# A change to a kernel

A Trainium2 kernel in Tile for eight cores. Each change is traced through the code before it is run; then its result is given, and at the end why.

## The inputs

From the reference program:

~~~python
kernel_name = 'mk_flamingo_gated_d1_seqx_r8_4a3276'
~~~

The reference program's inputs, by name, type and shape, before any split over the cores:

~~~text
x: bfloat16 [8, 128, 256]
ctx_2048: bfloat16 [8, 128, 256]
g_xattn: bfloat16 [1]
g_ffn: bfloat16 [1]
L0_xattn_wq: bfloat16 [256, 256]
L0_xattn_bq: bfloat16 [256]
L0_xattn_wkv: bfloat16 [512, 256]
L0_xattn_bkv: bfloat16 [512]
L0_xattn_wp: bfloat16 [256, 256]
L0_xattn_bp: bfloat16 [256]
L0_ffn_gate_weight: bfloat16 [64, 256]
L0_ffn_Wg: bfloat16 [64, 176, 256]
L0_ffn_Wu: bfloat16 [64, 176, 256]
L0_ffn_Wd: bfloat16 [64, 256, 176]
L0_ffn_Sg: bfloat16 [352, 256]
L0_ffn_Su: bfloat16 [352, 256]
L0_ffn_Sd: bfloat16 [256, 352]
~~~

## The kernel

This version passes the check below.

~~~python
from contextlib import ExitStack
import concourse.bass as bass
from concourse import mybir
ACT = mybir.ActivationFunctionType
ALU = mybir.AluOpType
AX = mybir.AxisListType
F32 = mybir.dt.float32
BF = mybir.dt.bfloat16
MAGIC = 12582912.0
PIECES = ((0, 4), (2, 6), (1, 5), (3,), (7,))
STORES = (((0,), 0, 4), ((1,), 2, 4), ((2,), 1, 4), ((3, 4), 3, 4))
NQ = len(PIECES)
GROUPS = [list(range(8))]
ALL = ("core_a", "core_b", "hbm")
def input_shard_spec():
    return {
        "x": (ALL, None, None),
        "ctx_2048": (ALL, None, None),
        "L0_ffn_Wg": (ALL, None, None),
        "L0_ffn_Wu": (ALL, None, None),
        "L0_ffn_Wd": (ALL, None, None),
    }
def kernel(tc, ins, outs):
    with ExitStack() as es:
        _body(es, tc, ins, outs)
def _body(es, tc, ins, outs):
    nc = tc.nc
    V, S, G, T = nc.vector, nc.scalar, nc.gpsimd, nc.tensor
    cp = es.enter_context(tc.tile_pool(name="cp", bufs=1))
    wk = es.enter_context(tc.tile_pool(name="wk", bufs=3))
    pA = es.enter_context(tc.tile_pool(name="pA", bufs=4, space=bass.MemoryType.PSUM))
    pB = es.enter_context(tc.tile_pool(name="pB", bufs=2, space=bass.MemoryType.PSUM))
    pC = es.enter_context(tc.tile_pool(name="pC", bufs=2, space=bass.MemoryType.PSUM))
    ET = mybir.EngineType
    es.enter_context(tc.manual_schedule(engines={ET.PE, ET.Activation, ET.DVE, ET.Pool}))
    def bank(pool, dt=F32):
        return pool.tile([128, 512 if dt == F32 else 1024], dt, tag="bank", name="bank")
    def sb(shape, dt, name):
        return cp.tile(shape, dt, name=name)
    def flat(ap):
        return ap.rearrange("p a b -> p (a b)")
    xall = [sb([128, 8, 128], BF, f"xall{k}") for k in range(2)]
    gall = sb([128, 8, 8], BF, "gall")
    tgr_all = sb([128, 8, 1], F32, "tgr_all")
    yr = [sb([128, len(cs), 256], BF, f"yr{q}") for q, cs in enumerate(PIECES)]
    fall = {}
    stored = [sb([128, 8 // step, 256], BF, f"stored{i}") for i, (_, _, step) in enumerate(STORES)]
    for (qs, r0, step), t in zip(STORES, stored):
        for q in qs:
            cs = [(c - r0) // step for c in PIECES[q]]
            fall[q] = t[:, cs[0] : cs[-1] + 1 : max(cs[-1] - cs[0], 1)]
    def exchange(out, in_, acquire=None, **kw):
        nonlocal cc, slots
        sem = next(slots)
        inc = cc.remote_dma_broadcast_einops(out, in_, remote_sem=sem, **kw)
        cc.wait_inc(sem, inc, acquire=[out if acquire is None else acquire])
    ALLGATHER = dict(repeat="R p f -> S p R f")
    ALLTOALL = dict(rearrange="R p S f -> S p R f")
    ROWS_TO_OWNER = dict(rearrange="R (S t) c f -> S (R t) c f", sizes=dict(t=16))
    ROWS_TO_ALL = dict(repeat="R (t c) f -> S (R t) c f", sizes=dict(t=16))
    x_sb = sb([128, 256], BF, "x_sb")
    nc.sync.dma_start(x_sb[:], ins["x"][0])
    ctx_sb = sb([128, 256], BF, "ctx_sb")
    wq_sb = sb([128, 2, 256], BF, "wq_sb")
    nc.scalar.dma_start(wq_sb[:], ins["L0_xattn_wq"].rearrange("(t p) h -> p t h", p=128))
    nc.sync.dma_start(ctx_sb[:], ins["ctx_2048"][0])
    wkv_sb = sb([128, 4, 256], BF, "wkv_sb")
    wkv_r = ins["L0_xattn_wkv"].rearrange("(t p) h -> p t h", p=128)
    nc.scalar.dma_start(wkv_sb[:, 0:2], wkv_r[:, 0:2])
    nc.sync.dma_start(wkv_sb[:, 2:4], wkv_r[:, 2:4])
    S.preload_act_table_set("natural_log_exp_and_others")
    bkv_b = sb([128, 512], BF, "bkv_b")
    nc.sync.dma_start(bkv_b[:], ins["L0_xattn_bkv"][:].unsqueeze(0).broadcast_to([128, 512]))
    wp_sb = sb([128, 2, 256], BF, "wp_sb")
    nc.sync.dma_start(wp_sb[:], ins["L0_xattn_wp"].rearrange("(t p) h -> p t h", p=128))
    bp_b = sb([128, 256], BF, "bp_b")
    nc.sync.dma_start(bp_b[:], ins["L0_xattn_bp"][:].unsqueeze(0).broadcast_to([128, 256]))
    gate_sb = sb([64, 256], BF, "gate_sb")
    sg_sb = sb([88, 4, 256], BF, "sg_sb")
    su_sb = sb([88, 4, 256], BF, "su_sb")
    sd_sb = sb([128, 2, 352], BF, "sd_sb")
    nc.sync.dma_start(sg_sb[:], ins["L0_ffn_Sg"].rearrange("(t p) h -> p t h", p=88))
    nc.sync.dma_start(su_sb[:], ins["L0_ffn_Su"].rearrange("(t p) h -> p t h", p=88))
    nc.sync.dma_start(sd_sb[:], ins["L0_ffn_Sd"].rearrange("(t p) m -> p t m", p=128))
    wT = {n: sb([128, 2, 1408], BF, "wT" + n) for n in "gu"}
    wdT = [sb([128, 1, 2048], BF, f"wdT{b}") for b in range(2)]
    for n in "gu":
        nc.sync.dma_start_transpose(out=wT[n][:], in_=ins["L0_ffn_W" + n].rearrange("e m h -> (e m) h"))
    wd_r = ins["L0_ffn_Wd"].rearrange("e h m -> (e h) m")
    for b in range(2):
        nc.sync.dma_start_transpose(out=wdT[b][:], in_=wd_r[:, 48 * b : 48 * b + 128])
    ident = sb([128, 128], BF, "ident")
    tri0 = sb([128, 128], BF, "tri0")
    tri = sb([128, 128], BF, "tri")
    G.memset(ident[:], 1.0)
    G.affine_select(out=ident[:], in_=ident[:], compare_op=ALU.is_equal, fill=0.0, base=0,
                    pattern=[[-1, 128]], channel_multiplier=1)
    bq_sb = sb([128, 2], BF, "bq_sb")
    nc.gpsimd.dma_start(bq_sb[:], ins["L0_xattn_bq"].rearrange("(t p) -> p t", p=128))
    gg = sb([128, 2], BF, "gg")
    nc.gpsimd.dma_start(gg[:, 0:1], ins["g_xattn"][:].unsqueeze(0).broadcast_to([128, 1]))
    nc.gpsimd.dma_start(gg[:, 1:2], ins["g_ffn"][:].unsqueeze(0).broadcast_to([128, 1]))
    nc.gpsimd.dma_start(gate_sb[:], ins["L0_ffn_gate_weight"][:, :])
    iota = sb([128, 96], BF, "iota")
    identf = sb([128, 128], F32, "identf")
    hbuf = [sb([128, 2, 128], BF, f"hbuf{i}") for i in range(3)]
    def pool_constants():
        G.iota(iota[:], pattern=[[1, 96]], base=1, channel_multiplier=0, allow_small_or_imprecise_dtypes=True)
        G.memset(tri0[:], 1.0)
        G.affine_select(out=tri0[:], in_=tri0[:], compare_op=ALU.is_gt, fill=0.0, base=0,
                        pattern=[[1, 128]], channel_multiplier=-1)
        G.tensor_scalar(tri[:], ident[:], -1024.0, None, ALU.mult)
        G.tensor_tensor(tri[:], tri[:], tri0[:], ALU.add)
    ones = sb([128, 128], BF, "ones")
    V.memset(ones[:], 1.0)
    avg = sb([128, 128], BF, "avg")
    V.memset(avg[:], 1.0 / 128.0)
    hm = sb([128, 2], F32, "hm")
    V.memset(hm[:, 0:1], 0.0)
    V.memset(hm[:, 1:2], 1.0)
    for g in range(4):
        V.memset(hm[32 * g : 32 * g + 16, 0:1], 1.0)
        V.memset(hm[32 * g : 32 * g + 16, 1:2], 0.0)
    msk = sb([128, 9, 8], BF, "msk")
    V.memset(msk[:, 8], 0.0)
    cm = sb([128, 8, 2], F32, "cm")
    V.memset(cm[:, :, 0], 95.0)
    off = sb([128, 9, 8], BF, "off")
    V.memset(off[:], 1024.0)
    V.memset(off[0:1], 1152.0)
    V.memset(off[:, 8], 0.0)
    eps = sb([128, 1], F32, "eps")
    V.memset(eps[:], 1e-5)
    ln127 = sb([128, 1], F32, "ln127")
    V.memset(ln127[:], -4.844187086458591)
    mg = sb([128, 2], F32, "mg")
    V.memset(mg[:, 0:1], MAGIC)
    V.memset(mg[:, 1:2], -MAGIC)
    vaug = sb([128, 16, 17], BF, "vaug")
    V.memset(vaug[:], 1.0)
    def w_amax(w, name):
        a = sb([128, 2], F32, name + "_amax")
        V.tensor_reduce(a[:], w[:], AX.X, ALU.max, apply_absolute_value=True)
        return a
    def w_scales(a, name):
        s = sb([128, 2], F32, name + "_s")
        V.tensor_scalar(s[:], a[:], 1.0 / 127.0, 1e-8, ALU.mult, ALU.max)
        inv = sb([128, 2], F32, name + "_inv")
        V.reciprocal(inv[:], s[:])
        return s, inv
    def evac(dst, src, eng):
        if eng is S:
            S.activation(dst, src, ACT.Copy)
        else:
            V.tensor_copy(dst, src)
    def warm(n, w=512, ps=None):
        ps = bank(pA) if ps is None else ps
        for _ in range(n):
            T.matmul(ps[:, 0:w], lhsT=ones[:], rhs=ones[:].unsqueeze(1).broadcast_to([128, w // 128, 128]), start=True, stop=True)
    def transposes(ps, blocks):
        for o, src in blocks:
            p, w = src.shape
            T.transpose(ps[0:w, o : o + p], src, ident[0:p, 0:p])
    spot = sb([128, 135], BF, "spot")
    V.memset(spot[:], 0.0)
    warm(6)
    st = sb([128, 6], F32, "st")
    V.bn_stats(st[:], x_sb[:])
    mv = sb([128, 2], F32, "mv")
    V.bn_aggr(mv[:], st[:])
    rstd = sb([128, 1], F32, "rstd")
    S.activation(rstd[:], mv[:, 1:2], ACT.Ln, bias=eps[:])
    S.activation(rstd[:], rstd[:], ACT.Exp, scale=-0.5, bias=ln127[:])
    xm = sb([128, 256], F32, "xm")
    G.tensor_scalar(xm[:], x_sb[:], -1.0, mv[:, 0:1], ALU.mult, ALU.add)
    psct = bank(pC, BF)
    for k in range(2):
        T.transpose(psct[:, k * 128 : (k + 1) * 128], ctx_sb[:, k * 128 : (k + 1) * 128], ident[:])
    pswk = bank(pB, BF)
    transposes(pswk, [((k * 2 + c) * 128, wkv_sb[:, c, k * 128 : (k + 1) * 128]) for k in range(2) for c in range(2)])
    pswv = bank(pB, BF)
    transposes(pswv, [((k * 2 + c) * 128, wkv_sb[:, 2 + c, k * 128 : (k + 1) * 128]) for k in range(2) for c in range(2)])
    warm(2, 256)
    wq_amax = w_amax(wq_sb, "wq")
    amax = sb([128, 1], F32, "amax1")
    V.tensor_reduce(amax[:], xm[:], AX.X, ALU.max, apply_absolute_value=True)
    s_wq = sb([128, 2], F32, "s_wq")
    V.tensor_scalar(s_wq[:], wq_amax[:], 1.0 / 127.0, 1e-8, ALU.mult, ALU.max)
    s1 = sb([128, 1], F32, "s1")
    V.tensor_scalar(s1[:], amax[:], rstd[:], 1e-8, ALU.mult, ALU.max)
    inv_wq = sb([128, 2], F32, "inv_wq")
    V.reciprocal(inv_wq[:], s_wq[:])
    inv1 = sb([128, 1], F32, "inv1")
    V.reciprocal(inv1[:], s1[:])
    s_wq4 = sb([128, 2], F32, "s_wq4")
    V.tensor_scalar(s_wq4[:], s_wq[:], 0.25, None, ALU.mult)
    k1 = sb([128, 1], F32, "k1")
    V.tensor_scalar(k1[:], inv1[:], rstd[:], -127.0, ALU.mult, ALU.mult)
    wq_t = sb([128, 2, 256], F32, "wq_t")
    wqi = sb([128, 2, 256], BF, "wqi")
    ctxT = sb([128, 2, 128], BF, "ctxT")
    wkT = sb([128, 2, 256], BF, "wkT")
    S.activation(flat(ctxT[:]), psct[:, 0:256], ACT.Copy)
    for c in range(2):
        G.tensor_scalar(wq_t[:, c], wq_sb[:, c], inv_wq[:, c : c + 1], MAGIC, ALU.mult, ALU.add)
    S.activation(flat(wkT[:]), pswk[:, 0:512], ACT.Copy)
    bpT = sb([128, 2], BF, "bpT")
    nc.gpsimd.dma_start(bpT[:], ins["L0_xattn_bp"].rearrange("(t p) -> p t", p=128))
    G.tensor_copy(identf[:], ident[:])
    pool_constants()
    xt = sb([128, 256], F32, "xt")
    V.tensor_scalar(xt[:], xm[:], k1[:], MAGIC, ALU.mult, ALU.add)
    V.tensor_scalar(wqi[:, 0], wq_t[:, 0], MAGIC, None, ALU.subtract)
    bq4 = sb([128, 2], F32, "bq4")
    V.tensor_scalar(bq4[:], bq_sb[:], 0.25, None, ALU.mult)
    xdq = sb([128, 256], BF, "xdq")
    V.tensor_scalar(xdq[:], xt[:], MAGIC, s1[:], ALU.subtract, ALU.mult)
    V.tensor_scalar(wqi[:, 1], wq_t[:, 1], MAGIC, None, ALU.subtract)
    psk = [bank(pA), bank(pA)]
    def keys(i):
        for c in range(2):
            for k in range(2):
                T.matmul(psk[i][:, c * 128 : (c + 1) * 128], lhsT=wkT[:, k, c * 128 : (c + 1) * 128], rhs=ctxT[:, k, :],
                         start=(k == 0), stop=False)
            T.matmul(psk[i][:, c * 128 : (c + 1) * 128], lhsT=bkv_b[:, c * 128 : (c + 1) * 128], rhs=avg[:],
                     start=False, stop=True)
    wqT = sb([128, 2, 256], BF, "wqT")
    keys(0)
    keys(1)
    psxd = bank(pB, BF)
    for k in range(2):
        T.transpose(psxd[:, k * 128 : (k + 1) * 128], xdq[:, k * 128 : (k + 1) * 128], ident[:])
    pswq = [bank(pC, BF), bank(pC, BF)]
    for c in range(2):
        for k in range(2):
            T.transpose(pswq[k][:, c * 128 : (c + 1) * 128], wqi[:, c, k * 128 : (k + 1) * 128], ident[:])
    k2 = sb([128, 2, 2, 128], BF, "k2")
    psk_v = [t[:, 0:256].rearrange("p (c f) -> p c f", c=2) for t in psk]
    xdqT = sb([128, 2, 128], BF, "xdqT")
    S.activation(k2[:, :, 1], psk_v[1], ACT.Copy, scale=hm[:, 1:2])
    V.tensor_scalar(k2[:, :, 0], psk_v[0], hm[:, 0:1], None, ALU.mult)
    V.tensor_copy(flat(xdqT[:]), psxd[:, 0:256])
    S.activation(wqT[:, 0], pswq[0][:, 0:256], ACT.Copy)
    V.tensor_copy(wqT[:, 1], pswq[1][:, 0:256])
    tg = sb([128, 2], F32, "tg")
    S.activation(tg[:], gg[:], ACT.Exp, scale=2.0)
    psq = [bank(pA), bank(pA)]
    for c in range(2):
        for k in range(2):
            T.matmul(psq[c][:, 0:128], lhsT=wqT[:, k, c * 128 : (c + 1) * 128], rhs=xdqT[:, k, :], start=(k == 0), stop=(k == 1))
    qT = [sb([128, 128], BF, f"qT{c}") for c in range(2)]
    V.tensor_scalar(qT[0][:], psq[0][:, 0:128], s_wq4[:, 0:1], bq4[:, 0:1], ALU.mult, ALU.add)
    S.activation(qT[1][:], psq[1][:, 0:128], ACT.Identity, scale=s_wq4[:, 1:2], bias=bq4[:, 1:2])
    wvT = sb([128, 2, 256], BF, "wvT")
    S.activation(flat(wvT[:]), pswv[:, 0:512], ACT.Copy)
    warm(4, 256)
    wp_amax = w_amax(wp_sb, "wp")
    pss = [None] * 4
    pst = [None] * 4
    negmax = sb([128, 4, 4], BF, "negmax")
    pT = sb([128, 4, 4, 128], BF, "pT")
    for g in range(4):
        pss[g] = bank(pA)
        for c in range(2):
            sl = slice(32 * g, 32 * g + 32)
            T.matmul(pss[g][:, c * 256 : (c + 1) * 256], lhsT=qT[c][sl, :], rhs=k2[sl, c].rearrange("p r f -> p (r f)"),
                     start=True, stop=True)
    psv = bank(pB)
    def scores_t(g, pool):
        pst[g] = bank(pool)
        sl = slice(32 * g, 32 * g + 32)
        for i in range(4):
            c, r = i // 2, i % 2
            T.matmul(pst[g][:, i * 128 : (i + 1) * 128], lhsT=k2[sl, c, r, :], rhs=qT[c][sl, :], start=(i == 0), stop=False)
    scores_t(0, pC)
    scores_t(1, pC)
    scores_t(2, pB)
    def rowmax(g, eng=V):
        eng.tensor_reduce(negmax[:, g], pss[g][:, :].rearrange("p (a b) -> p a b", b=128), AX.X, ALU.max, negate=True)
    def exps(g):
        for i in range(4):
            T.matmul(pst[g][:, i * 128 : (i + 1) * 128], lhsT=negmax[:, g, i : i + 1].broadcast_to([128, 128]), rhs=ident[:],
                     start=False, stop=(i == 3))
        S.activation(pT[:, g].rearrange("p a b -> p (a b)"), pst[g][:, :], ACT.Exp)
    def pv(pso, g):
        for i in range(4):
            h = 8 * (i // 2) + 2 * g + i % 2
            T.matmul(pso[:, h * 17 : (h + 1) * 17], lhsT=pT[:, g, i, :], rhs=vaug[:, h, :], start=True, stop=True)
    den = sb([128, 4], F32, "den")
    inv = sb([128, 4], F32, "inv")
    s_wp, inv_wp = den[:, 0:2], inv[:, 0:2]
    wp_t = sb([128, 2, 256], F32, "wp_t")
    wpi = sb([128, 2, 256], F32, "wpi")
    gsum = sb([64, 1], F32, "gsum")
    gc = sb([64, 256], F32, "gc")
    S.activation(gc[:], gate_sb[:], ACT.Copy, scale=1.0 / 256.0, accum_out=gsum[:])
    S.activation(gc[:], gate_sb[:], ACT.Identity, scale=-1.0, bias=gsum[:])
    G.tensor_scalar(den[:, 2:4], tg[:], 1.0, 1.0, ALU.mult, ALU.add)
    G.tensor_scalar(s_wp, wp_amax[:], 1.0 / 127.0, 1e-8, ALU.mult, ALU.max)
    for t in hbuf:
        G.memset(t[:], 0.0)
    for k in range(2):
        T.matmul(psv[:, 0:256], lhsT=ctxT[:, k, :], rhs=wvT[:, k, :], start=(k == 0), stop=False)
    T.matmul(psv[:, 0:256], lhsT=ident[:], rhs=bkv_b[:, 256:512], start=False, stop=True)
    S.activation(vaug[:, :, 0:16], psv[:, 0:256].rearrange("p (h d) -> p h d", d=16), ACT.Copy)
    rowmax(0)
    exps(0)
    rowmax(1)
    V.reciprocal(inv[:], den[:])
    G.tensor_scalar(tg[:], inv[:, 2:4], -2.0, 1.0, ALU.mult, ALU.add)
    for c in range(2):
        G.tensor_scalar(wp_t[:, c], wp_sb[:, c], inv_wp[:, c : c + 1], MAGIC, ALU.mult, ALU.add)
    bpf = sb([128, 2], F32, "bpf")
    bpg = sb([128, 2, 2], BF, "bpg")
    G.tensor_scalar(bpf[:], bpT[:], tg[:, 0:1], 1.0, ALU.mult, ALU.mult)
    G.tensor_copy(bpg[:, 0], bpf[:])
    G.tensor_tensor(bpg[:, 1], bpf[:], bpg[:, 0], ALU.subtract)
    c1 = ExitStack()
    cc = c1.enter_context(tc.collective(replica_groups=GROUPS, shared_outs=[xall[0][:], xall[1][:], gall[:], tgr_all[:]], sems=4))
    slots = iter(cc.sems)
    exps(1)
    scores_t(3, pA)
    rowmax(2)
    exps(2)
    wC = sb([128, 2, 8, 128], BF, "wC")
    for i, n in enumerate("gu"):
        G.tensor_copy(wC[:, :, :, i * 64 : i * 64 + 64], wT[n][:].rearrange("p k (e m) -> p k e m", e=8)[:, :, :, 112:176])
    psg = bank(pB)
    for k in range(2):
        T.transpose(psg[:, k * 64 : (k + 1) * 64], gc[:, k * 128 : (k + 1) * 128], identf[0:64, 0:64])
    rowmax(3)
    exps(3)
    psoA = bank(pA)
    pv(psoA, 0)
    pv(psoA, 1)
    pv(psoA, 2)
    psxt = bank(pB, BF)
    for k in range(2):
        T.transpose(psxt[:, k * 128 : (k + 1) * 128], x_sb[:, k * 128 : (k + 1) * 128], ident[:])
    xT = sb([128, 2, 128], BF, "xT")
    for c in range(2):
        V.tensor_scalar(wpi[:, c], wp_t[:, c], MAGIC, s_wp[:, c : c + 1], ALU.subtract, ALU.mult)
    xb = sb([128, 256], F32, "xb")
    V.scalar_tensor_tensor(out=xb[:], in0=bp_b[:], scalar=tg[:, 0:1], in1=x_sb[:], op0=ALU.mult, op1=ALU.add)
    gateT = sb([128, 2, 64], F32, "gateT")
    S.activation(flat(gateT[:]), psg[:, 0:128], ACT.Copy, scale=-1.0)
    S.activation(flat(xT[:]), psxt[:, 0:256], ACT.Copy)
    gate2 = sb([128, 2, 2, 64], BF, "gate2")
    S.activation(gate2[:, :, 0], gateT[:], ACT.Copy)
    pswp = bank(pC)
    def wp_transpose(c):
        for k in range(2):
            T.transpose(pswp[:, (k * 2 + c) * 128 : (k * 2 + c + 1) * 128], wpi[:, c, k * 128 : (k + 1) * 128], identf[:])
    wp_transpose(0)
    psoB = bank(pA)
    pv(psoB, 3)
    wp_transpose(1)
    wpT = sb([128, 2, 256], BF, "wpT")
    S.activation(flat(wpT[:]), pswp[:, :], ACT.Copy)
    psw2 = bank(pC)
    for k in range(2):
        for t in range(2):
            T.matmul(psw2[:, k * 64 : (k + 1) * 64], lhsT=wpi[:, t, k * 128 : (k + 1) * 128], rhs=gateT[:, t],
                     start=(t == 0), stop=(t == 1))
    w2 = sb([128, 2, 2, 64], BF, "w2")
    psw2_v = psw2[:, 0:128].rearrange("p (k e) -> p k e", k=2)
    S.activation(w2[:, :, 0], psw2_v, ACT.Copy)
    wbank = bank(pA)
    swT = {n: sb([128, 2, 352], BF, "swT" + n) for n in "gu"}
    UNITS = (0, 128, 224)
    sdT = sb([128, 3, 256], BF, "sdT")
    def prep_s(n, w):
        ps = bank(pB, BF)
        transposes(ps, [(k * 352 + t * 88, w[:, t, k * 128 : (k + 1) * 128]) for k in range(2) for t in range(4)])
        evac(flat(swT[n][:]), ps[:, 0:704], S)
    prep_s("g", sg_sb)
    prep_s("u", su_sb)
    rs = sb([128, 2, 8], F32, "rs")
    o_sb = sb([128, 2, 8, 16], F32, "o_sb")
    so = sb([128, 2], F32, "so")
    def recip(pso, q0, q1):
        o_v = pso[:, 0:272].rearrange("p (c q d) -> p c q d", c=2, d=17)
        V.reciprocal(rs[:, :, q0:q1].unsqueeze(3), o_v[:, :, q0:q1, 16:17])
    def normalise(pso, q0, q1):
        o_v = pso[:, 0:272].rearrange("p (c q d) -> p c q d", c=2, d=17)
        V.tensor_tensor(o_sb[:, :, q0:q1], o_v[:, :, q0:q1, 0:16],
                        rs[:, :, q0:q1].unsqueeze(3).broadcast_to([128, 2, q1 - q0, 16]), ALU.mult)
    def absmax(q0, q1, i):
        V.tensor_reduce(so[:, i : i + 1], o_sb[:, :, q0:q1], AX.XYZ, ALU.max, apply_absolute_value=True)
    recip(psoA, 0, 6)
    normalise(psoA, 0, 6)
    recip(psoB, 6, 8)
    absmax(0, 6, 0)
    normalise(psoB, 6, 8)
    V.tensor_scalar(so[:, 0:1], so[:, 0:1], 1e-8 * 127.0, None, ALU.max)
    absmax(6, 8, 1)
    V.tensor_scalar(so[:, 0:1], so[:, 0:1], so[:, 1:2], 1.0 / 127.0, ALU.max, ALU.mult)
    invo = sb([128, 1], F32, "invo")
    V.reciprocal(invo[:], so[:, 0:1])
    sotg = sb([128, 1], F32, "sotg")
    V.tensor_tensor(sotg[:], so[:, 0:1], tg[:, 0:1], ALU.mult)
    ot = sb([128, 256], F32, "ot")
    V.tensor_scalar(ot[:], o_sb[:].rearrange("p c q d -> p (c q d)"), invo[:], MAGIC, ALU.mult, ALU.add)
    psot = bank(pC)
    for k in range(2):
        T.transpose(psot[:, k * 128 : (k + 1) * 128], ot[:, k * 128 : (k + 1) * 128], identf[:])
    psxg = bank(pB)
    odqT = sb([128, 2, 128], BF, "odqT")
    V.tensor_tensor(gate2[:, :, 1], gateT[:], gate2[:, :, 0], ALU.subtract)
    V.tensor_tensor(w2[:, :, 1], psw2_v, w2[:, :, 0], ALU.subtract)
    V.tensor_scalar(flat(odqT[:]), psot[:, 0:256], MAGIC, None, ALU.subtract)
    terms = [(xT[:, k], gate2[:, k, i]) for k in range(2) for i in range(2)]
    terms += [(bpg[:, a, k : k + 1].broadcast_to([128, 128]), gate2[:, k, i]) for k in range(2) for a, i in ((0, 0), (0, 1), (1, 0))]
    for n, (src, rhs) in enumerate(terms):
        T.matmul(psxg[:, 0:64], lhsT=src, rhs=rhs, start=(n == 0), stop=(n == len(terms) - 1))
    xg = sb([128, 64], F32, "xg")
    V.tensor_copy(xg[:], psxg[:, 0:64])
    psx = bank(pA)
    for k in range(2):
        T.matmul(psx[:, 0:256], lhsT=odqT[:, k, :], rhs=wpT[:, k, :], start=(k == 0), stop=(k == 1))
    psl = bank(pA)
    for k in range(2):
        for i in range(2):
            T.matmul(psl[:, 0:64], lhsT=odqT[:, k, :], rhs=w2[:, k, i], start=(k == 0 and i == 0), stop=(k == 1 and i == 1))
    psd = bank(pA, BF)
    transposes(psd, [(t * 256 + c * 128, sd_sb[:, c, u : u + 128]) for t, u in enumerate(UNITS) for c in range(2)])
    warm(5, 512, wbank)
    x1 = sb([128, 256], F32, "x1")
    V.scalar_tensor_tensor(out=x1[:], in0=psx[:, 0:256], scalar=sotg[:], in1=xb[:], op0=ALU.mult, op1=ALU.add)
    lgs = sb([128, 64], F32, "lgs")
    V.scalar_tensor_tensor(out=lgs[:], in0=psl[:, 0:64], scalar=sotg[:], in1=xg[:], op0=ALU.mult, op1=ALU.add)
    st2 = sb([128, 6], F32, "st2")
    V.bn_stats(st2[:], x1[:])
    lg = lgs[:].rearrange("p (a b) -> p a b", b=8)
    gm = sb([128, 8], F32, "gm")
    V.tensor_reduce(gm[:], lg, AX.X, ALU.max)
    mv2 = sb([128, 2], F32, "mv2")
    V.bn_aggr(mv2[:], st2[:])
    rstd2 = sb([128, 1], F32, "rstd2")
    S.activation(rstd2[:], mv2[:, 1:2], ACT.Ln, bias=eps[:])
    S.activation(rstd2[:], rstd2[:], ACT.Exp, scale=-0.5)
    g8 = sb([128, 8], F32, "g8")
    V.max(g8[:], gm[:])
    pen = sb([128, 8], F32, "pen")
    V.tensor_scalar(pen[:], gm[:], g8[:, 2:3], -1e30, ALU.is_lt, ALU.mult)
    lgm = sb([128, 64], F32, "lgm")
    V.tensor_scalar(lgm[:], lgs[:], g8[:, 0:1], None, ALU.subtract)
    tmp = sb([128, 8, 8], F32, "tmp")
    V.tensor_tensor(tmp[:], lg, pen[:].unsqueeze(2).broadcast_to([128, 8, 8]), ALU.add)
    nb = sb([128, 1], F32, "nb")
    V.tensor_scalar(nb[:], mv2[:, 0:1], rstd2[:], -1.0, ALU.mult, ALU.mult)
    E = sb([128, 64], F32, "E")
    esum = sb([128, 1], F32, "esum")
    S.activation(E[:], lgm[:], ACT.Exp, scale=rstd2[:], accum_out=esum[:])
    xnb = sb([128, 256], BF, "xnb")
    S.activation(xnb[:], x1[:], ACT.Identity, scale=rstd2[:], bias=nb[:])
    S.preload_act_table_set("silu_and_others")
    t8 = sb([128, 8], F32, "t8")
    V.max(t8[:], flat(tmp[:]))
    top = sb([128, 64], F32, "top")
    V.tensor_scalar(top[:], flat(tmp[:]), t8[:, 5:6], None, ALU.is_ge)
    gw = sb([128, 8, 8], BF, "gw")
    V.scalar_tensor_tensor(out=flat(gw[:]), in0=E[:], scalar=1e-30, in1=top[:], op0=ALU.max, op1=ALU.mult)
    tgr = sb([128, 1], F32, "tgr")
    V.reciprocal(tgr[:], esum[:])
    V.tensor_tensor(tgr[:], tgr[:], tg[:, 1:2], ALU.mult)
    exchange(gall[:], gw[:], **ALLTOALL)
    for k in range(2):
        exchange(xall[k][:], xnb[:, k * 128 : (k + 1) * 128], **ALLGATHER)
    psxn = bank(pC, BF)
    for k in range(2):
        T.transpose(psxn[:, k * 128 : (k + 1) * 128], xnb[:, k * 128 : (k + 1) * 128], ident[:])
    xnTb = sb([128, 2, 128], BF, "xnTb")
    V.tensor_copy(flat(xnTb[:]), psxn[:, 0:256])
    exchange(tgr_all[:], tgr[:], **ALLGATHER)
    c1.close()
    V.tensor_scalar(flat(msk[:, 0:8]), flat(gall[:]), 0.0, None, ALU.is_gt)
    psg = bank(pB)
    psu = bank(pB)
    def shared_up(ps, n, t):
        for k in range(2):
            T.matmul(ps[:, t * 128 : (t + 1) * 128], lhsT=swT[n][:, k, UNITS[t] : UNITS[t] + 128], rhs=xnTb[:, k, :],
                     start=(k == 0), stop=(k == 1))
    evac(flat(sdT[:]), psd[:, 0:768], S)
    for t in range(2):
        shared_up(psg, "g", t)
    wb = sb([128, 2, 4, 8, 2], BF, "wb")
    wn = sb([128, 2, 4, 8], F32, "wn")
    wv = gall[:].rearrange("p j (h e) -> p h e j", h=2)
    psp = bank(pC)
    T.matmul(psp[:, 0:72], lhsT=avg[:], rhs=flat(off[:]), start=True, stop=False)
    T.matmul(psp[:, 0:72], lhsT=tri[:], rhs=flat(msk[:]), start=False, stop=False)
    for i in range(8):
        n = 8 - i
        T.matmul(psp[:, (i + 1) * 8 : 72].rearrange("p (a b) -> p a b", b=8), lhsT=ones[:],
                 rhs=msk[:, i, :].unsqueeze(1).broadcast_to([128, n, 8]), start=False, stop=(i == 7))
    psp_v = psp[:, 0:64].rearrange("p (j h e) -> p h e j", h=2, e=4)
    shared_up(psg, "g", 2)
    for t in range(3):
        shared_up(psu, "u", t)
    hs_g = sb([128, 384], BF, "hs_g")
    S.activation(hs_g[:], psg[:, 0:384], ACT.Silu)
    hs = sb([128, 3, 128], BF, "hs")
    lb = sb([128, 2, 4, 8, 2], BF, "lb")
    nn = sb([128, 2, 4, 8], F32, "nn")
    def labels(hf):
        V.tensor_copy(lb[:, hf], psp_v[:, hf].unsqueeze(3).broadcast_to([128, 4, 8, 2]))
    sel = sb([128, 2, 3, 8, 128], BF, "sel")
    selw = sb([128, 2, 3, 8, 128], BF, "selw")
    def px(ap):
        return ap.rearrange("p j (s two) -> p j s two", two=2)
    def row(a, b):
        return iota[:, a:b].rearrange("p (s two) -> p s two", two=2).unsqueeze(1).broadcast_to([128, 8, (b - a) // 2, 2])
    def dup(t, hf, e, n):
        return t[:, hf, e].unsqueeze(2).broadcast_to([128, 8, n, 2])
    def build(hf, e, j0=0, j1=8):
        if e < 3:
            V.tensor_tensor(px(sel[:, hf, e, j0:j1, 0:94]), row(0, 94)[:, j0:j1], dup(lb, hf, e, 47)[:, j0:j1], ALU.is_equal)
        else:
            for t in range(3):
                a, b = 96, 128 if t < 2 else 126
                V.tensor_tensor(px(sel[:, hf, t, :, a:b]), row(32 * t, 32 * t + b - a), dup(lb, hf, 3, (b - a) // 2), ALU.is_equal)
            V.tensor_tensor(sel[:, hf, 2, :, 126:128], nn[:, hf, 3].unsqueeze(2).broadcast_to([128, 8, 2]),
                            cm[:, hf * 4 + 3].unsqueeze(1).broadcast_to([128, 8, 2]), ALU.is_equal)
    def last(hf):
        V.tensor_tensor(sel[:, hf, :, :, 94:96], psp_v[:, hf, 0:3].unsqueeze(3).broadcast_to([128, 3, 8, 2]),
                        cm[:, hf * 4 : hf * 4 + 3].unsqueeze(2).broadcast_to([128, 3, 8, 2]), ALU.is_equal)
    selT = sb([128, 2, 3, 8, 128], BF, "selT")
    def weigh(hf, t):
        V.tensor_tensor(px(selw[:, hf, t, :, 0:96]), px(sel[:, hf, t, :, 0:96]), dup(wb, hf, t, 48), ALU.mult)
        G.tensor_tensor(px(selw[:, hf, t, :, 96:128]), px(sel[:, hf, t, :, 96:128]), dup(wb, hf, 3, 16), ALU.mult)
    def share(hf, t):
        for e, c in ((t, 95),) + ((3, 127),) * (t == 2):
            V.scalar_tensor_tensor(out=selw[:, hf, t, :, c], in0=nn[:, hf, e], scalar=96.0, in1=wb[:, hf, e, :, 0],
                                   op0=ALU.is_ge, op1=ALU.mult)
        nc.sync.dma_start_transpose(out=selT[:, hf, t], in_=selw[:, hf, t].rearrange("p j s -> p (j s)"))
    xgT = sb([128, 2, 4, 2, 96], BF, "xgT")
    def gather(hf, e, eng):
        ps = bank(pA)
        for k, j in [(k, j) for a in (0, 4) for k in range(2) for j in range(a, a + 4)]:
                dst = ps[:, k * 96 : (k + 1) * 96]
                T.matmul(dst if e < 3 else dst.rearrange("p (t s) -> p t s", t=3), lhsT=xall[k][:, j, :],
                         rhs=sel[:, hf, e, j, 0:96] if e < 3 else sel[:, hf, :, j, 96:128],
                         start=(k == 0 and j == 0), stop=(k == 1 and j == 7))
        evac(flat(xgT[:, hf, e]), ps[:, 0:192], eng)
    oe = sb([128, 2, 3, 256], BF, "oe")
    psh, hh, hgs = {}, {}, {}
    def up(e):
        hf, e4 = e // 4, e % 4
        psh[e] = bank(pC)
        o = e * 176
        for i, w in enumerate((wT["g"][:, :, o : o + 128], wC[:, :, e], wT["u"][:, :, o : o + 128])):
            for k in range(2):
                T.matmul(psh[e][:, i * 96 : (i + 1) * 96], lhsT=w[:, k], rhs=xgT[:, hf, e4, k, :], start=(k == 0), stop=(k == 1))
        hg = wk.tile([128, 192], BF, name="hg", tag="hg")
        S.activation(hg[:], psh[e][:, 0:192], ACT.Silu)
        hgs[e] = hg
    def hidden(e):
        hh[e] = hbuf[e % 3]
        V.tensor_tensor(hh[e][0:112, 0, 0:96], psh[e][0:112, 192:288], hgs[e][0:112, 0:96], ALU.mult)
        V.tensor_tensor(hh[e][64:128, 1, 0:96], psh[e][64:128, 96:192], hgs[e][0:64, 96:192], ALU.mult)
    def down(e):
        hf, e4 = e // 4, e % 4
        pse = bank(pA)
        for m in range(2):
            T.matmul(pse[:, 0:256], lhsT=hh[e][:, m, :], rhs=wdT[m][:, 0, e * 256 : (e + 1) * 256], start=(m == 0), stop=(m == 1))
        if e4 < 3:
            S.activation(oe[0:96, hf, e4, :], pse[0:96, 0:256], ACT.Copy)
        else:
            for t in range(3):
                evac(oe[96:128, hf, t, :], pse[32 * t : 32 * t + 32, 0:256], S)
    for hf in range(2):
        G.tensor_tensor(wn[:, hf], wv[:, hf], tgr_all[:, :, 0].unsqueeze(1).broadcast_to([128, 4, 8]), ALU.mult)
        G.tensor_copy(wb[:].rearrange("p h e j two -> p (h e) j two")[:, 4 * hf : 4 * hf + 4],
                      wn[:, hf].unsqueeze(3).broadcast_to([128, 4, 8, 2]))
    labels(0)
    V.tensor_scalar(cm[:, :, 1], psp[:, 64:72], 96.0, None, ALU.max)
    build(0, 0, 0, 4)
    last(0)
    build(0, 0, 4, 8)
    gather(0, 0, S)
    build(0, 1)
    gather(0, 1, S)
    build(0, 2)
    up(0)
    gather(0, 2, S)
    labels(1)
    V.tensor_copy(nn[:], psp_v)
    build(0, 3)
    last(1)
    build(1, 0)
    hidden(0)
    up(1)
    gather(0, 3, S)
    hs_u = sb([128, 384], F32, "hs_u")
    S.activation(hs_u[:], psu[:, 0:384], ACT.Copy)
    G.memset(sdT[0:32, 2], 0.0)
    weigh(0, 0)
    share(0, 0)
    hidden(1)
    down(0)
    up(2)
    gather(1, 0, S)
    build(1, 1)
    weigh(0, 1)
    share(0, 1)
    hidden(2)
    down(1)
    up(3)
    gather(1, 1, S)
    G.tensor_tensor(flat(hs[:]), hs_u[:], hs_g[:], ALU.mult)
    build(1, 2)
    weigh(0, 2)
    share(0, 2)
    hidden(3)
    down(2)
    up(4)
    gather(1, 2, S)
    build(1, 3)
    weigh(1, 0)
    share(1, 0)
    hidden(4)
    down(3)
    up(5)
    gather(1, 3, S)
    weigh(1, 1)
    hidden(5)
    share(1, 1)
    down(4)
    up(6)
    weigh(1, 2)
    hidden(6)
    share(1, 2)
    down(5)
    up(7)
    pssh = bank(pB)
    for t in range(3):
        T.matmul(pssh[:, 0:256], lhsT=hs[:, t, :], rhs=sdT[:, t, :], start=(t == 0), stop=(t == 2))
    hidden(7)
    down(6)
    V.tensor_reduce(spot[:, 7::8], ident[:].rearrange("p (r t) -> p t r", r=8), AX.X, ALU.max)
    yp = [sb([128, len(cs), 256], BF, f"yp{q}") for q, cs in enumerate(PIECES)]
    psy = {}
    PARTS = [((pA, 0, 256, S),)] * 3 + [((pB, 0, 256, S),), ((pA, 0, 128, S), (pB, 128, 256, V))]
    def combine(q, hf):
        if hf == 0:
            psy[q] = [bank(p[0]) for p in PARTS[q]]
        for ps, (_, c0, c1, _) in zip(psy[q], PARTS[q]):
            w = c1 - c0
            for t in range(3):
                for i, c in enumerate(PIECES[q]):
                    T.matmul(ps[:, i * w : (i + 1) * w], lhsT=flat(selT[:, hf, t])[:, c::8], rhs=oe[:, hf, t, c0:c1],
                             start=(hf == 0 and t == 0 and i == 0), stop=(hf == 1 and t == 2 and i == len(PIECES[q]) - 1))
    def send(q):
        n = len(PIECES[q])
        for ps, (_, c0, c1, eng) in zip(psy[q], PARTS[q]):
            dst = flat(yp[q][:]) if n > 1 else yp[q][:, 0, c0:c1]
            evac(dst, ps[:, 0 : n * (c1 - c0)], eng)
        exchange(yr[q][:], yp[q][:], **ROWS_TO_OWNER)
    def rows(q):
        return slice(PIECES[q][0], None, 8 // len(PIECES[q]))
    FINAL = [((pC, 0, 256, V),), ((pC, 0, 256, V),), ((pA, 0, 256, V),), ((pB, 0, 256, S),), ((pA, 0, 128, S), (pA, 128, 256, V))]
    psf = {}
    def add_base(q):
        psf[q] = [bank(p[0]) for p in FINAL[q]]
        for ps, (_, c0, c1, _) in zip(psf[q], FINAL[q]):
            for i in range(2):
                T.matmul(ps[:, 0 : c1 - c0], lhsT=ident[:], rhs=base2[:, i, c0:c1], start=(i == 0), stop=False)
    def final(q):
        fin = sb([128, 256], BF, f"fin{q}")
        n = len(PIECES[q])
        added = q in psf
        if not added:
            psf[q] = [bank(FINAL[q][0][0])]
        for ps, (_, c0, c1, _) in zip(psf[q], FINAL[q]):
            for i, c in enumerate(PIECES[q]):
                T.matmul(ps[:, 0 : c1 - c0], lhsT=spot[:, 7 - c : 135 - c], rhs=yr[q][:, i, c0:c1],
                         start=(i == 0 and not added), stop=(i == n - 1))
        for ps, (_, c0, c1, eng) in zip(psf[q], FINAL[q]):
            if added:
                evac(fin[:, c0:c1], ps[:, 0 : c1 - c0], eng)
            else:
                V.tensor_tensor(fin[:], ps[:, 0:256], base[:], ALU.add)
        exchange(fall[q], fin[rows(q), :], **ROWS_TO_ALL)
    def store(i):
        _, r0, step = STORES[i]
        mine = outs[0].rearrange("r (t w) f -> (r t) w f", w=8)
        (nc.sync, nc.sync, nc.gpsimd, nc.sync)[i].dma_start(mine[:, r0::step, :], stored[i][:])
    combine(0, 0)
    down(7)
    combine(1, 0)
    behind = sb([128, 1], BF, "behind")
    G.tensor_copy(behind[96:128], oe[96:128, 1, 2, 0:1])
    cc = es.enter_context(tc.collective(replica_groups=GROUPS, shared_outs=[t[:] for t in yr + stored], sems=2 * NQ))
    slots = iter(cc.sems)
    combine(2, 0)
    combine(0, 1)
    combine(3, 0)
    base = sb([128, 256], F32, "base")
    V.scalar_tensor_tensor(out=base[:], in0=pssh[:, 0:256], scalar=tg[:, 1:2], in1=x1[:], op0=ALU.mult, op1=ALU.add)
    base2 = sb([128, 2, 256], BF, "base2")
    V.tensor_copy(base2[:, 0], base[:])
    V.tensor_tensor(base2[:, 1], base[:], base2[:, 0], ALU.subtract)
    send(0)
    combine(1, 1)
    send(1)
    combine(2, 1)
    send(2)
    combine(4, 0)
    combine(3, 1)
    send(3)
    combine(4, 1)
    send(4)
    final(0)
    final(1)
    add_base(3)
    final(2)
    add_base(4)
    store(0)
    store(1)
    final(3)
    final(4)
    store(2)
    store(3)
~~~

## The check

Each version is built for the chip and then run in the instruction-level simulator with its race detector on. The run must end, and the outputs must be finite and agree with the reference within bounds. A version can fail by a data race, a semaphore race, a deadlock, NaN or inf, wrong values, a read of memory that it has not written, or a refusal by the build. The simulator fills memory that was never written with NaN and refuses most reads of bytes that still belong to an earlier tile. Tile gives a tile its slot at its first write; tiles of one tag take their slots in the order in which the code first writes them, while other ready work may be reordered; a deadlock over slots is found when the kernel is built.

## Change 1, to the kernel above

~~~diff
--- before.py
+++ after.py
@@ -641,6 +641,8 @@
     V.tensor_reduce(spot[:, 7::8], ident[:].rearrange("p (r t) -> p t r", r=8), AX.X, ALU.max)
     yp = [sb([128, len(cs), 256], BF, f"yp{q}") for q, cs in enumerate(PIECES)]
     psy = {}
+    yred = sb([128, 256], BF, "yred")
+    V.memset(yred[:], 0.0)
     PARTS = [((pA, 0, 256, S),)] * 3 + [((pB, 0, 256, S),), ((pA, 0, 128, S), (pB, 128, 256, V))]
     def combine(q, hf):
         if hf == 0:
@@ -656,6 +658,11 @@
         for ps, (_, c0, c1, eng) in zip(psy[q], PARTS[q]):
             dst = flat(yp[q][:]) if n > 1 else yp[q][:, 0, c0:c1]
             evac(dst, ps[:, 0 : n * (c1 - c0)], eng)
+        if q == 4:
+            sem = next(slots)
+            inc = cc.remote_dma_broadcast_einops(yred[7::8], yp[q][:, 0], remote_sem=sem, reduce="R (S t) f -> S t f", op=ALU.add, sizes=dict(t=16))
+            cc.wait_inc(sem, inc, acquire=[yred[7::8]], acquire_for_writing=[yp[4][:]])
+            return
         exchange(yr[q][:], yp[q][:], **ROWS_TO_OWNER)
     def rows(q):
         return slice(PIECES[q][0], None, 8 // len(PIECES[q]))
@@ -668,6 +675,10 @@
                 T.matmul(ps[:, 0 : c1 - c0], lhsT=ident[:], rhs=base2[:, i, c0:c1], start=(i == 0), stop=False)
     def final(q):
         fin = sb([128, 256], BF, f"fin{q}")
+        if q == 4:
+            V.tensor_tensor(fin[:], yred[:], base[:], ALU.add)
+            exchange(fall[q][:], fin[rows(q), :], **ROWS_TO_ALL)
+            return
         n = len(PIECES[q])
         added = q in psf
         if not added:
@@ -691,11 +702,11 @@
     combine(1, 0)
     behind = sb([128, 1], BF, "behind")
     G.tensor_copy(behind[96:128], oe[96:128, 1, 2, 0:1])
-    cc = es.enter_context(tc.collective(replica_groups=GROUPS, shared_outs=[t[:] for t in yr + stored], sems=2 * NQ))
+    cc = es.enter_context(tc.collective(replica_groups=GROUPS, shared_ins=[yp[4][:]], shared_outs=[t[:] for t in yr + stored + [yred]], sems=2 * NQ))
     slots = iter(cc.sems)
     combine(2, 0)
+    combine(3, 0)
     combine(0, 1)
-    combine(3, 0)
     base = sb([128, 256], F32, "base")
     V.scalar_tensor_tensor(out=base[:], in0=pssh[:, 0:256], scalar=tg[:, 1:2], in1=x1[:], op0=ALU.mult, op1=ALU.add)
     base2 = sb([128, 2, 256], BF, "base2")
@@ -715,7 +726,6 @@
     final(1)
     add_base(3)
     final(2)
-    add_base(4)
     store(0)
     store(1)
     final(3)
~~~

### Trace

1. The hunks in order.
   - Hunk 1: new SBUF tile `yred` [128, 256] BF in `cp`, zeroed by `V.memset(yred[:], 0.0)`.
   - Hunk 2: `send(4)` no longer calls `exchange(yr[4], yp[4])`. It issues `remote_dma_broadcast_einops(yred[7::8], yp[q][:, 0], reduce="R (S t) f -> S t f", op=ALU.add)` and a `wait_inc` with `acquire` and `acquire_for_writing`.
   - Hunk 3: `final(4)` becomes one VectorE add of `yred` and `base`, then the row exchange.
   - Hunk 4: the second collective gains `shared_ins=[yp[4][:]]` and `yred` in `shared_outs`; `combine(3, 0)` moves before `combine(0, 1)`.
   - Hunk 5: `add_base(4)` is dropped, and with it two `pA` banks.

2. Rows and shapes. For q=4, `PIECES[4]` is `(7,)`, so `yp[4]` is [128, 1, 256] and `yp[4][:, 0]` is [128, 256]. The pattern `(S t)` with t=16 gives S=8, so owner S receives 16 rows. `yred[7::8]` names partitions 7, 15, ..., 127, which is 16 rows. The `lhsT` columns `flat(selT)[:, 7::8]` are (j, s//8) for tokens 8t+7, so row t of owner j is token 8t+7, which lands on partition 8t+7. The old `spot[:, 0:128]` placed the eight-core sum on the same partitions. The arithmetic target is right.

3. `final(4)`. Are all bytes of `yred` written before the full-tile read? The memset covers 128 partitions, and the reduction covers sixteen. The 112 others stay 0.0, so `fin` is finite everywhere. The add has two SBUF inputs, BF and F32, both starting at partition 0, which is legal on VectorE. `rows(4)` is `slice(7, None, 8)`, so only the sixteen useful rows leave. `base` holds x1 plus the gated shared part, so dropping `base2` for this piece loses nothing. `fall[4]` is `t[:, 1:2:1]`, and `[:]` on it keeps the shape. This closes.

4. Semaphores. `sems=2 * NQ` is 10. `send(0)` to `send(4)` take five and `final(0)` to `final(4)` take five, since `send(4)` still calls `next(slots)` once and `final(4)` goes through `exchange`. No slot is missing or reused.

5. PSUM order. The `pB` tag is written as `psg`, `psu`, `pssh`, `psy[3]`, then the second half of `psy[4]`, then `psf[3]`. With two slots, `psy[3]` takes the slot of `psu`, whose reader `S.activation(hs_u[:], psu...)` comes much earlier. `psy[4][1]` takes the slot of `pssh`, read by the `base` line, which precedes `combine(4, 0)`. `psf[3]` takes the slot of `psy[3]`, evacuated in `send(3)`. The move of `combine(3, 0)` allocates nothing in `pA`, and `combine(0, 1)` adds to a bank already open. Accumulation groups keep separate banks. No cycle appears. Dropping `add_base(4)` only shortens the `pA` sequence.

6. `yr[4]`. It remains in `shared_outs` but receives nothing and is read by nothing, since `final(4)` returns before the `spot` matmul. What the builder does with a shared output never acquired is not printed.

7. The life of `yp[4]`. `tc.collective(... shared_ins=[yp[4][:]] ...)` stands before `combine(2, 0)`. The first writes of `yp[4]` are in `send(4)`: ScalarE evacuates columns 0:128 and VectorE columns 128:256 after `combine(4, 1)`. Thus the tile is handed to the peers as an input several phases before any byte of it exists. The body of the collective is not printed, so the direction of the reducing transfer is left open, and both directions are taken.

8. Pull direction: does anything order a peer's write of its `yp[4]` before another core's read of it? If owner 0 gathers and adds the eight sources, it reads rows 0 to 15 of `yp[4]` on cores 0 to 7. Core 0's own reads follow core 0's own evacuations. For core 5, the only exchange of readiness printed is the opening of the collective, at which point `yp[4]` was unwritten. The sends 0 to 3 carry other tiles on other semaphores, and their waits name `yr[0]` to `yr[3]`. `wait_inc(sem, inc, acquire=[yred[7::8]], acquire_for_writing=[yp[4][:]])` comes after the transfer is issued, so it guards later uses and not the remote read. The evacuations themselves write a shared input before it has been taken back. No printed line orders core 5's evacuation before core 0's read.

9. Push direction: if each core R adds its sixteen rows into the owner's `yred`, eight accumulating transfers name the same bytes, 16 partitions of 512 bytes on each owner. The Trainium skill's page on DMA says that an accumulate reads its destination and writes it later with nothing holding the bytes between, and that another accumulate's write landing in the gap is lost; the earlier transfer's semaphore must be waited for. Here all eight share one phase with one `sem` and one wait for the total. Is there a turn-taking line between R=0 and R=1? None is printed. The zero fill is ordered, since the memset precedes the opening that lists `yred` in `shared_outs`, but that orders only the first value and not the adds among themselves.

10. Could symmetric cores hide the gap? The engines and cores run independently, and the race detector judges ordering rather than timing. In the passing form each source wrote its own rows `(R t)` of `yr[4]`, so no two cores shared bytes and no core read a peer's memory. The reduction removes that separation.

11. Weighing. Index, shape, slot and semaphore-count checks close. The reducing transfer of `send(4)` stays open under either direction: a remote read of `yp[4]` unordered with the peer's evacuation, or eight unordered read-modify-writes of `yred[7::8]`. A refusal by the build over the shared input, or a read of unwritten bytes, is possible but rests on unprinted code. The forecast is a data race on `yp[4]` or `yred`.

Verdict before the run: it fails with a data race (chance of passing: 14 in 100).

### Result

The version failed with a data race.

~~~text
concourse.bass_interp.WorkerRaceCondition: Worker process crashed during simulation: 1 (exit code 1), 2 (exit code 1), 3 (exit code 1), 4 (exit code 1), 5 (exit code 1), 6 (exit code 1), 7 (exit code 1), 8 (exit code 1)
Worker 1 raised bass_rust.RaceCondition: Multi-core race on yp4_965: prior op issued by core 0, current op issued by core 4 (detected on core 0)
READ(yp4_965) without proper synchronization with prior op WRITE(yp4_965) which is core 0 Activation instruction #65, but this READ is only synchronized with core 0 Activation instructions through #60.
Prior Instruction I-1055 : ACT Activation wait:S[PE_88]>=430 out=[dt.bfloat16@yp4_965_set:[[256, 128], [1, 128]]] in=[dt.float32@bank_1035_set:[[512, 128], [1, 128]], 0, 1, 0] func=ActivationFunctionType.Copy  update:S[Activation_88]++1 layer=timed_kernel
Current Instruction I-1057 :  PL RemoteDMABroadcastHostgenTriggerAnt wait:S[Activation_88]>=63 out=[dt.bfloat16@yred_966_set+1792:[[2048, 16], [1, 256]]] in=[dt.bfloat16@yp4_965_set:[[256, 128], [1, 256]]] contiguous_bytes=512 remote_sem=109 remote_sem_name=collective_8_88 local_sem_update=SyncUpdate(sync_type='semaphore', id=133, ant_name='DMAHOSTGEN2_88', update_mode='sem-add-imm', update_value=16, update_reg=None) src_stride_d=4194304 src_stride_i=262144 src_stride_j=0 dst_stride_s=0 dst_stride_i=2097152 dst_stride_j=0 dim_i=16 dim_j=1 dst_shared=False cce=1 cce_dtype=6 replica_group_size=8 [cut]
Prior Instruction Traceback:
File "kernel.py", line 25, in kernel
_body(es, tc, ins, outs)
File "kernel.py", line 724, in _body
send(4)
File "kernel.py", line 660, in send
evac(dst, ps[:, 0 : n * (c1 - c0)], eng)
File "kernel.py", line 153, in evac
S.activation(dst, src, ACT.Copy)
~~~

## Trying a fix

Step 8 found it. The message's prior write, Activation #65, is core 0's `evac` in `send(4)`; core 4's reducing read I-1057 is ordered only through #60. The repair must tell every puller that all eight `yp[4]` tiles are written.

~~~diff
--- before.py
+++ after.py
@@ -660,4 +660,10 @@
             evac(dst, ps[:, 0 : n * (c1 - c0)], eng)
         if q == 4:
+            rdy = sb([128, 2], BF, "rdy")
+            V.tensor_copy(rdy[:], yp[q][:, 0, 127:129])
+            rdy_all = yr[q][:, 0, 0:16].rearrange("p (r f) -> p r f", r=8)
+            sem = next(slots)
+            inc = cc.remote_dma_broadcast_einops(rdy_all, rdy[:], remote_sem=sem, **ALLGATHER)
+            cc.wait_inc(sem, inc, acquire=[rdy_all], block_collective=True)
             sem = next(slots)
             inc = cc.remote_dma_broadcast_einops(yred[7::8], yp[q][:, 0], remote_sem=sem, reduce="R (S t) f -> S t f", op=ALU.add, sizes=dict(t=16))
@@ -703,5 +709,5 @@
     behind = sb([128, 1], BF, "behind")
     G.tensor_copy(behind[96:128], oe[96:128, 1, 2, 0:1])
-    cc = es.enter_context(tc.collective(replica_groups=GROUPS, shared_ins=[yp[4][:]], shared_outs=[t[:] for t in yr + stored + [yred]], sems=2 * NQ))
+    cc = es.enter_context(tc.collective(replica_groups=GROUPS, shared_ins=[yp[4][:]], shared_outs=[t[:] for t in yr + stored + [yred]], sems=2 * NQ + 1))
     slots = iter(cc.sems)
     combine(2, 0)
~~~

The copy of columns 127 and 128 follows both evacuations, and its push carries that order to every core. The blocking wait holds each pull until all eight pushes have landed. The unused `yr[4]` takes the tokens; the slots become 11. All cores push before they block, so no cycle appears. The risks are the rounding of the reduced sum and a fault that the race hid in the reduction's completion. Chance of passing: 77 in 100.

The patched version passed the check.

The run confirms that the token pushes and the blocking wait order every pull after the peers' evacuations, and that the feared rounding stayed within bounds; the patched version was not run on a chip. It cures the fault and keeps the reduction. It gives up an overlap: Pool and this collective's later sends, those of `final(0)` to `final(3)` included, are held until all eight cores have filled `yp[4]`. No other exchange uses `reduce=`.

## Why change 1 failed

By a settled rule of the tools, a broadcast with `reduce=` is a read: each receiver pulls its slice from all eight cores' sources, so it needs an order with every peer's evacuation. Before the change, `exchange(yr[q][:], yp[q][:], **ROWS_TO_OWNER)` was a push: the sender read its own `yp[4]`, ordered locally, and the owner's reads of `yr[4]` waited through `acquire`.

On a chip this does harm (not run): the message shows no order between core 0's Activation #65 and core 4's read, and the Trainium skill's big-picture page calls unsynchronised access to the same memory a real hazard, so core 4 can sum bytes that core 0 has not yet written.

The trace in hindsight. Steps 7 and 8 decided it. The printed code left the direction open, and the settled rule and the cross-core READ choose the pull. Step 9 follows the push as a hypothesis, "if each core R adds", and that danger does not arise: each owner reads. Step 6's doubt over the unused `yr[4]` is answered as far as the build goes: the message comes from the simulation, so the build did not refuse it; in the patched version that tile receives the tokens. The patched version keeps the reduce and `shared_ins`, so what was missing was the order with the peers and not another form of transfer.

To carry over. When a pushed exchange becomes a `reduce=` broadcast, look for what tells each receiver that every peer has filled its source; here the order with the peer did not reach the evacuation, so a source listed in `shared_ins` and filled after the opening needs an order, whatever gives it, from its filling to the peers' reads.
